# Sync-engine issue order for second-half x loads and output stores in a four-stage conditional residual kernel

A Trainium2 kernel in raw Bass, reviewed for correctness before it was run.

## The reference

~~~python
import numpy as np
import jax
import jax.numpy as jnp
def _softmax(x, axis=-1):
    return jax.nn.softmax(x, axis=axis)
def _gelu(x):
    return jax.nn.gelu(x, approximate=True)
def _silu(x):
    return jax.nn.silu(x)
def _sigmoid(x):
    return jax.nn.sigmoid(x)
def _layernorm(x, axis=-1, eps=1e-05):
    m = jnp.mean(x, axis=axis, keepdims=True)
    v = jnp.var(x, axis=axis, keepdims=True)
    return (x - m) / jnp.sqrt(v + eps)
def _scatter_add(tgt, idx, src, axis=0):
    return tgt.at[idx].add(src)
def _segment_sum(src, seg, n):
    return jax.ops.segment_sum(src, seg, n)
kernel_name = 'mk_cond_resid_d4_seqx_r2_d2f28e'
def setup_inputs(seed: int=0):
    np.random.seed(seed)
    _w = jnp.asarray
    def _rec_inputs():
        import jax
        import jax.numpy as jnp
        _rk = jax.random.key(seed)
        x = -0.0001546 + 1 * jax.random.normal(jax.random.fold_in(_rk, 1), (8, 512, 512), jnp.float32)
        _lenS = 512 - jax.random.randint(jax.random.fold_in(_rk, 7), (8,), 0, max(1, 512 // 4) + 1, jnp.int32)
        _lenS2 = 512 - jax.random.randint(jax.random.fold_in(_rk, 8), (8,), 0, max(1, 512 // 4) + 1, jnp.int32)
        itok_B_1_98 = jax.random.randint(jax.random.fold_in(_rk, 11), (8,), 1, 99, jnp.int32)
        itok_B_0_7 = jax.random.randint(jax.random.fold_in(_rk, 12), (8,), 0, 8, jnp.int32)
        fside_BxSxS_0 = 4.13588e-05 + 0.999923 * jax.random.normal(jax.random.fold_in(_rk, 13), (8, 512, 512), jnp.float32)
        itok_B_18_1004 = jax.random.randint(jax.random.fold_in(_rk, 14), (8,), 18, 1005, jnp.int32)
        itok_B_0_30 = jax.random.randint(jax.random.fold_in(_rk, 15), (8,), 0, 31, jnp.int32)
        return (x, itok_B_1_98, itok_B_0_7, fside_BxSxS_0, itok_B_18_1004, itok_B_0_30)
    x, itok_B_1_98, itok_B_0_7, fside_BxSxS_0, itok_B_18_1004, itok_B_0_30 = _rec_inputs()
    def _L0_cond_setup():
        import jax, jax.numpy as jnp
        import numpy as np
        B = 128
        D = 512
        K = 100
        key = jax.random.key(seed)
        kx, kt, ks = jax.random.split(key, 3)
        x = jax.random.normal(kx, (B, D, D), dtype=jnp.float32)
        T = jax.random.normal(kt, (K, D, D), dtype=jnp.float32)
        fwd_steps = jax.random.randint(ks, (B,), 1, K + 1, dtype=jnp.int64)
        return {'x': x, 'fwd_steps': fwd_steps, 'T': T}
    _L0_cond_all = _L0_cond_setup()
    _L0_cond_in = {k: v for k, v in _L0_cond_all.items() if k in ('T',)}
    del _L0_cond_all
    def _L1_cond_setup():
        import jax, jax.numpy as jnp
        import numpy as np
        S, O, H = (8, 512, 512)
        B, N = (32, 256)
        key = jax.random.key(seed)
        k1, k2, k3, k4 = jax.random.split(key, 4)
        x = jax.random.normal(k1, (B, N, H), dtype=jnp.float32)
        subject_id = jax.random.randint(k2, (B,), 0, S)
        wbound = jnp.sqrt(2.0 / 6.0) * jnp.sqrt(3.0 / H)
        weight = jax.random.uniform(k3, (S, O, H), minval=-wbound, maxval=wbound, dtype=jnp.float32)
        bbound = 1.0 / jnp.sqrt(H)
        bias = jax.random.uniform(k4, (S, O), minval=-bbound, maxval=bbound, dtype=jnp.float32)
        return {'x': x, 'subject_id': subject_id, 'weight': weight, 'bias': bias}
    _L1_cond_all = _L1_cond_setup()
    _L1_cond_in = {k: v for k, v in _L1_cond_all.items() if k in ('weight', 'bias')}
    del _L1_cond_all
    def _L2_cond_setup():
        import jax, jax.numpy as jnp
        import numpy as np
        B, L1, L2, DIN, DOUT, H = (8, 512, 512, 512, 512, 16)
        DH = DOUT // H
        SCALE = 1.0 / np.sqrt(DH).astype(np.float32)
        key = jax.random.key(seed)
        ks = jax.random.split(key, 13)
        s = 0.02
        return {'seq1': jax.random.normal(ks[0], (B, L1, DIN), jnp.float32), 'seq2': jax.random.normal(ks[1], (B, L2, DIN), jnp.float32), 'seq_len1': jax.random.randint(ks[2], (B,), 1, L1 + 1, jnp.int32), 'Wq': jax.random.normal(ks[3], (DIN, DOUT), jnp.float32) * s, 'bq': jnp.zeros((DOUT,), jnp.float32), 'Wk': jax.random.normal(ks[4], (DIN, DOUT), jnp.float32) * s, 'bk': jnp.zeros((DOUT,), jnp.float32), 'Wv': jax.random.normal(ks[5], (DIN, DOUT), jnp.float32) * s, 'bv': jnp.zeros((DOUT,), jnp.float32), 'Wo': jax.random.normal(ks[6], (DOUT, DOUT), jnp.float32) * s, 'bo': jnp.zeros((DOUT,), jnp.float32), 'b_prev': jax.random.normal(ks[7], (1, 1, DIN), jnp.float32) * s, 'b_self': jax.random.normal(ks[8], (1, 1, DIN), jnp.float32) * s}
    _L2_cond_all = _L2_cond_setup()
    _L2_cond_in = {k: v for k, v in _L2_cond_all.items() if k in ('Wq', 'bq', 'Wk', 'bk', 'Wv', 'bv', 'Wo', 'bo', 'b_prev', 'b_self')}
    del _L2_cond_all
    def _L3_cond_setup():
        import jax, jax.numpy as jnp
        import numpy as np
        C, I, O = (32, 512, 512)
        B, T = (64, 256)
        key = jax.random.key(seed)
        kx, kc, kw, kb = jax.random.split(key, 4)
        x = jax.random.normal(kx, (B, T, I), dtype=jnp.float32)
        cat_ids = jax.random.randint(kc, (B,), 0, C)
        W = 0.02 * jax.random.normal(kw, (C, I, O), dtype=jnp.float32)
        b = jnp.zeros((C, O), dtype=jnp.float32)
        return {'x': x, 'cat_ids': cat_ids, 'W': W, 'b': b}
    _L3_cond_all = _L3_cond_setup()
    _L3_cond_in = {k: v for k, v in _L3_cond_all.items() if k in ('W', 'b')}
    del _L3_cond_all
    return {'x': x, 'itok_B_1_98': itok_B_1_98, 'itok_B_0_7': itok_B_0_7, 'fside_BxSxS_0': fside_BxSxS_0, 'itok_B_18_1004': itok_B_18_1004, 'itok_B_0_30': itok_B_0_30, 'L0_cond_T': _L0_cond_in['T'], 'L1_cond_weight': _L1_cond_in['weight'], 'L1_cond_bias': _L1_cond_in['bias'], 'L2_cond_Wq': _L2_cond_in['Wq'], 'L2_cond_bq': _L2_cond_in['bq'], 'L2_cond_Wk': _L2_cond_in['Wk'], 'L2_cond_bk': _L2_cond_in['bk'], 'L2_cond_Wv': _L2_cond_in['Wv'], 'L2_cond_bv': _L2_cond_in['bv'], 'L2_cond_Wo': _L2_cond_in['Wo'], 'L2_cond_bo': _L2_cond_in['bo'], 'L2_cond_b_prev': _L2_cond_in['b_prev'], 'L2_cond_b_self': _L2_cond_in['b_self'], 'L3_cond_W': _L3_cond_in['W'], 'L3_cond_b': _L3_cond_in['b']}
def reference(x, itok_B_1_98, itok_B_0_7, fside_BxSxS_0, itok_B_18_1004, itok_B_0_30, L0_cond_T, L1_cond_weight, L1_cond_bias, L2_cond_Wq, L2_cond_bq, L2_cond_Wk, L2_cond_bk, L2_cond_Wv, L2_cond_bv, L2_cond_Wo, L2_cond_bo, L2_cond_b_prev, L2_cond_b_self, L3_cond_W, L3_cond_b):
    import jax
    import jax.numpy as jnp
    def _L0_cond_ref(x, fwd_steps, T):
        import jax, jax.numpy as jnp
        import numpy as np
        B = 128
        D = 512
        K = 100
        Tb = T[fwd_steps - 1]
        return jnp.einsum('bij,bjk->bik', Tb, x)
    def _L1_cond_ref(x, subject_id, weight, bias):
        import jax, jax.numpy as jnp
        import numpy as np
        S, O, H = (8, 512, 512)
        B, N = (32, 256)
        W = weight[subject_id]
        b = bias[subject_id]
        y = jnp.einsum('bnh,boh->bno', x, W) + b[:, None, :]
        return y
    def _L2_cond_ref(seq1, seq2, seq_len1, Wq, bq, Wk, bk, Wv, bv, Wo, bo, b_prev, b_self):
        import jax, jax.numpy as jnp
        import numpy as np
        B, L1, L2, DIN, DOUT, H = (8, 512, 512, 512, 512, 16)
        DH = DOUT // H
        SCALE = 1.0 / np.sqrt(DH).astype(np.float32)
        b, l1, _ = seq1.shape
        l2 = seq2.shape[1]
        query = seq2 + b_self
        key = jnp.concatenate([seq1 + b_prev, seq2 + b_self], 1)
        value = jnp.concatenate([seq1, seq2], 1)
        q = (query @ Wq + bq).reshape(b, l2, H, DH).transpose(0, 2, 1, 3)
        k = (key @ Wk + bk).reshape(b, l1 + l2, H, DH).transpose(0, 2, 1, 3)
        v = (value @ Wv + bv).reshape(b, l1 + l2, H, DH).transpose(0, 2, 1, 3)
        score_prev = jnp.einsum('bhqd,bhkd->bhqk', q, k[:, :, :l1]) * SCALE
        score_self = (q * k[:, :, l1:]).sum(-1, keepdims=True) * SCALE
        mask = jnp.arange(l1)[None, :] < seq_len1[:, None]
        score_prev = jnp.where(mask[:, None, None, :], score_prev, -jnp.inf)
        score = jnp.concatenate([score_prev, score_self], -1)
        weights = jax.nn.softmax(score, axis=-1)
        attn = jnp.einsum('bhqk,bhkd->bhqd', weights[..., :-1], v[:, :, :l1])
        attn = attn + weights[..., -1:] * v[:, :, l1:]
        attn = attn.transpose(0, 2, 1, 3).reshape(b, l2, H * DH)
        return attn @ Wo + bo
    def _L3_cond_ref(x, cat_ids, W, b):
        import jax, jax.numpy as jnp
        import numpy as np
        C, I, O = (32, 512, 512)
        B, T = (64, 256)
        selected_W = W[cat_ids]
        selected_b = b[cat_ids]
        if x.ndim == 2:
            return jnp.einsum('bi,bio->bo', x, selected_W) + selected_b
        return jnp.einsum('bti,bio->bto', x, selected_W) + selected_b[:, None, :]
    x = x + _L0_cond_ref(x, itok_B_1_98, L0_cond_T)
    x = x + _L1_cond_ref(x, itok_B_0_7, L1_cond_weight, L1_cond_bias)
    x = x + _L2_cond_ref(x, fside_BxSxS_0, itok_B_18_1004, L2_cond_Wq, L2_cond_bq, L2_cond_Wk, L2_cond_bk, L2_cond_Wv, L2_cond_bv, L2_cond_Wo, L2_cond_bo, L2_cond_b_prev, L2_cond_b_self)
    x = x + _L3_cond_ref(x, itok_B_0_30, L3_cond_W, L3_cond_b)
    return x
_drawn_inputs = setup_inputs
def setup_inputs(seed=0):
    import zlib
    import numpy as np
    out = dict(_drawn_inputs(seed))
    spreads = {'L2_cond_bq': (0.0, 0.1),
     'L2_cond_bk': (0.0, 2.0),
     'L2_cond_bv': (0.0, 2.0),
     'L2_cond_bo': (0.0, 2.0),
     'L3_cond_b': (0.0, 2.0)}
    factors = {'L1_cond_bias': 59.167, 'L2_cond_b_prev': 64.0, 'L2_cond_b_self': 8.0}
    for name, (base, spread) in spreads.items():
        noise = np.random.default_rng([zlib.crc32(name.encode()), seed]).standard_normal(out[name].shape)
        drawn = base * np.exp(spread * noise) if base else spread * noise
        out[name] = jnp.asarray(drawn.astype(out[name].dtype))
    for name, factor in factors.items():
        out[name] = (out[name] * factor).astype(out[name].dtype)
    return out
~~~

## The kernel before

This version passed the check below.

Parts that the change does not touch are left out, as marked.

~~~python
from contextlib import ExitStack
import concourse.bass as bass
from concourse import mybir
F32 = mybir.dt.float32
F32R = mybir.dt.float32r
I32 = mybir.dt.int32
ALU = mybir.AluOpType
ACT = mybir.ActivationFunctionType
AX = mybir.AxisListType
P = 128
B = 8
D = 512
C = D // P
DH = 32
G = 4
HG = P // DH
SCALE = float(DH) ** -0.5
MASKED = -1e30
ROW_MASK = 3 * DH
ROW_MAX = 3 * DH + 1
K_MAX = 3 * DH + 1
K_ALL = 3 * DH + 2
RAW_SETUP = 4
RAW_L0 = 3
RAW_BODY = 6
UNITS_L0 = C
UNITS_BODY = 9 * C
U_L1, U_PROJ0, U_V, U_PROJ, U_L0 = 0, C, 2 * C, 3 * C, 6 * C
UNIT_Q, UNIT_K, UNIT_KSELF, UNIT_VSELF = range(4)
TILES = 2 * C
def build(nc, x_blk, xT, Tt, w1_blk, b1, seqT, wq, wk, wv, wo, bq, bk, bv, bo, b_prev, b_self,
          w3_blk, b3, steps, subjects, lengths, cats, consts, iota, out):
    with ExitStack() as ctx:
        def sb(name, shape, dt=F32):
            return ctx.enter_context(nc.sbuf_tensor(name, shape, dt))
        def sem(name):
            return ctx.enter_context(nc.semaphore(name))
        wq_s = sb("wq_s", [P, 2, C, D], F32R)
        wk_s = sb("wk_s", [P, 2, C, D], F32R)
        wv_s = sb("wv_s", [P, 2, C, D], F32R)
        wo_s = sb("wo_s", [P, 2, C, D], F32R)
        kst = sb("kst", [P, 2, HG, D], F32R)
        qst = sb("qst", [P, 2, HG, D], F32R)
        x1h, x1l = kst[:, 0], qst[:, 0]
        ts_s = sb("ts_s", [P, 2, C, D], F32R)
        x2_s = sb("x2_s", [P, 2, C, D], F32R)
        at_s = sb("at_s", [P, 2, C, D], F32R)
        xres = sb("xres", [P, C, D])
        wblk = sb("wblk", [P, 2, 2, D], F32R)
        raw = sb("raw", [P, C, D])
        v_sb = sb("v_sb", [P, C, D])
        probs = sb("probs", [P, 2, 2, D])
        q_f = sb("q_f", [P, D])
        q_hi = sb("q_hi", [P, D], F32R)
        q_lo = sb("q_lo", [P, D], F32R)
        k_hi = sb("k_hi", [P, D], F32R)
        k_lo = sb("k_lo", [P, D], F32R)
        vself = sb("vself", [P, 2, D])
        nself = sb("nself", [P, D])
        negm = sb("negm", [P, D], F32R)
        mx_rep = negm[:, :].bitcast(F32)
        num = sb("num", [P, D])
        den = sb("den", [P, D])
        mx = sb("mx", [P, C, HG])
        cst = sb("cst", [P, 2 * P + DH])
        ident, blocks, ones = cst[:, 0:P], cst[:, P:2 * P], cst[:, 2 * P:]
        bcol = sb("bcol", [P, 7, C])
        BQ, BKSELF, BK, BV, BO, B1, B3 = range(7)
        bvec = sb("bvec", [P, 2, C])
        bvs = sb("bvs", [P, 2, C, 2], F32R)
        idx = sb("idx", [1, 3, B], I32)
        len_i = sb("len_i", [B, 1], I32)
        len_f = sb("len_f", [B, 1])
        masks = nc.dram_tensor("masks", (B + 1, D), F32, kind="Internal").ap()
        gb = [ctx.enter_context(nc.psum_tensor(f"gb{n}", [P, D], F32)) for n in range(2)]
        sc = [ctx.enter_context(nc.psum_tensor(f"sc{n}", [P, 2, D], F32)) for n in range(2)]
        pv = ctx.enter_context(nc.psum_tensor("pv", [P, D], F32))
        dn = ctx.enter_context(nc.psum_tensor("dn", [P, D], F32))
        idx_in, consts_in = sem("idx_in"), sem("consts_in")
        mask_made, mask_kept = sem("mask_made"), sem("mask_kept")
        w_hi, w_lo = sem("w_hi"), sem("w_lo")
        bias_mm, bias_ready = sem("bias_mm"), sem("bias_ready")
        raw_in = [sem(f"raw_in{s}") for s in range(C)]
        w1_hi, w1_lo = sem("w1_hi"), sem("w1_lo")
        xb_hi, xb_lo = sem("xb_hi"), sem("xb_lo")
        w3_hi, w3_lo = sem("w3_hi"), sem("w3_lo")
        t_hi, t_lo = sem("t_hi"), sem("t_lo")
        sq_hi, sq_lo = sem("sq_hi"), sem("sq_lo")
        gemm_ready = sem("gemm_ready")
        x1_sum, x1_hi, x1_lo = sem("x1_sum"), sem("x1_hi"), sem("x1_lo")
        x2_part, x2_sum, x2_hi, x2_lo = sem("x2_part"), sem("x2_sum"), sem("x2_hi"), sem("x2_lo")
        x3_sum, x3_hi, x3_lo = sem("x3_sum"), sem("x3_hi"), sem("x3_lo")
        out_ready, out_kept = sem("out_ready"), [sem(f"out_kept{m}") for m in range(C)]
        b1_in, b3_in = sem("b1_in"), sem("b3_in")
        q_ready, qhi_ready, q_split = sem("q_ready"), sem("qhi_ready"), sem("q_split")
        prod_ready, vself_ready, v_ready = sem("prod_ready"), sem("vself_ready"), sem("v_ready")
        khi_ready, k_split = sem("khi_ready"), sem("k_split")
        qst_in = [sem(f"qst_in{s}") for s in range(2)]
        kst_in = [sem(f"kst_in{s}") for s in range(2)]
        s_ready, red_ready = sem("s_ready"), sem("red_ready")
        mxrep_ready, mt_ready = sem("mxrep_ready"), sem("mt_ready")
        ss_ready, nself_ready = sem("ss_ready"), sem("nself_ready")
        negm_ready, negm_in = sem("negm_ready"), sem("negm_in")
        arg_ready, eself_ready, wself_ready = sem("arg_ready"), sem("eself_ready"), sem("wself_ready")
        probs_ready, probs_used = sem("probs_ready"), sem("probs_used")
        taken = sem("taken")
        den_ready, num_ready = sem("den_ready"), sem("num_ready")
        recip_ready, norm_ready, at_hi, at_lo = sem("recip_ready"), sem("norm_ready"), sem("at_hi"), sem("at_lo")
        def wait(eng, s, value):
            if not (isinstance(value, int) and value <= 0):
                eng.wait_ge(s, value)
        def units(i):
            return UNITS_L0 + UNITS_BODY * i
        def raws(i):
            return RAW_SETUP + RAW_L0 + RAW_BODY * i
        def raw_shared(w, n):
            return n, RAW_L0 + w + 1
        def raw_l0(i, n):
            return n % C, (0 if isinstance(i, int) and i == 0 else raws(i - 1) + 2) + n // C + 1
        def raw_w1(i, m):
            return m, raws(i) + 1
        def raw_seq(i, kc):
            return kc, raws(i) + 2
        def raw_w3(i, m, last):
            return m, raws(i) + (3 if last else RAW_BODY)
        def q_filled(i, g):
            return 16 * ((2 * i + g // 2 + 1) * 3 * HG + (1 if g % 2 else i + 1))
        def k_filled(i, g):
            return 16 * ((2 * i + g // 2 + 1) * 3 * HG + i + 1 + (1 if g % 2 else i + 1))
        def cols(m):
            return slice(P * m, P * m + P)
        block = ctx.enter_context(nc.Block())
        @block.sync
        def _(sp):
            def flat(src):
                return src.rearrange("a p n -> (a p) n")
            def load(src, slot_count, used, value):
                slot, _ = slot_count
                wait(sp, used, value)
                sp.dma_start(raw[:, slot], src).then_inc(raw_in[slot], 16)
            def index(which, i, least, most):
                return sp.value_load(idx[0:1, which, bass.ds(i, 1)], min_val=least, max_val=most)
            def load_t(i, used, value):
                t = index(0, i, 1, 100) - 1
                for n in range(C):
                    load(flat(Tt[bass.ds(t, 1), n]), raw_l0(i, n), used, value + n + 1 if used else 0)
            def load_x(i, first, second):
                for n in (tuple(range(C, 2 * C)) if first else ()) + ((8, 10, 9, 11) if second else ()):
                    m = (n - C) // 2
                    src = flat((x_blk if n % 2 == 0 else xT)[bass.ds(i, 1), m])
                    if n < 2 * C:
                        load(src, raw_l0(i, n), t_lo, C * i + n - C + 1)
                    else:
                        load(src, raw_l0(i, n), (xb_lo, x1_lo)[n % 2], C * i + m - 2 + 1)
            def load_w1(i):
                s = index(1, i, 0, 7)
                wait(sp, x2_part, C * i)
                sp.dma_start(bcol[:, B1], flat(b1[bass.ds(s, 1)])).then_inc(b1_in, 16)
                for m in range(C):
                    if isinstance(i, int) and i == 0:
                        load(flat(w1_blk[bass.ds(s, 1), m]), raw_w1(i, m), w_lo, 1 + 3 * C + m + 1)
                    else:
                        load(flat(w1_blk[bass.ds(s, 1), m]), raw_w1(i, m), w3_lo, C * (i - 1) + m + 1)
            def fill(stack, s, parts, filled):
                for n, part in parts:
                    for h in range(HG):
                        sp.dma_start(stack[DH * n:DH * n + DH, s, h].bitcast(F32),
                                     part[DH * h:DH * h + DH, :].bitcast(F32)).then_inc(filled, 16)
            def fill_row(stack, row, s, source, filled):
                sp.dma_start(stack[row:row + 1, s].bitcast(F32),
                             source.rearrange("a (o n) -> a o n", o=1).to_broadcast([1, HG, D])).then_inc(filled, 16)
            def fill_q(i, g):
                s = g % 2
                sp.wait_ge(qhi_ready, G * i + g + 1)
                if g == 0:
                    sp.wait_ge(x2_sum, C * (i + 1))
                if g == 0 or g == 1 and isinstance(i, int) and i == 0:
                    fill_row(qst, ROW_MASK, s, masks[B:B + 1, :], qst_in[s])
                fill(qst, s, ((0, q_hi), (2, q_hi)), qst_in[s])
                sp.wait_ge(q_split, G * i + g + 1)
                fill(qst, s, ((1, q_lo),), qst_in[s])
            def fill_k(i, g):
                s = g % 2
                if g < 2:
                    fill_row(kst, ROW_MASK, s, masks[bass.ds(i, 1), :], kst_in[s])
                if g == 0 or g == 1 and isinstance(i, int) and i == 0:
                    fill_row(kst, ROW_MAX, s, masks[B:B + 1, :], kst_in[s])
                sp.wait_ge(khi_ready, G * i + g + 1)
                fill(kst, s, ((0, k_hi), (1, k_hi)), kst_in[s])
                sp.wait_ge(k_split, G * i + g + 1)
                fill(kst, s, ((2, k_lo),), kst_in[s])
            def load_seq(i, kc):
                load(flat(seqT[bass.ds(i, 1), kc]), raw_seq(i, kc), w1_lo, C * i + kc + 1)
            def body(i, last):
                for kc in range(2, C):
                    load_seq(i, kc)
                fill_q(i, 0)
                fill_k(i, 0)
                if not last:
                    load_t(i + 1, sq_lo, C * i)
                for g in range(1, G):
                    fill_q(i, g)
                    fill_k(i, g)
                if not last:
                    load_x(i + 1, True, True)
                c = index(2, i, 0, 31)
                wait(sp, out_ready, C * i)
                sp.dma_start(bcol[:, B3], flat(b3[bass.ds(c, 1)])).then_inc(b3_in, 16)
                for m in range(C):
                    used, value = ((sq_lo, C * i + m + 1) if last
                                   else ((xb_lo, x1_lo)[m % 2], C * (i + 1) + 2 + m // 2 + 1))
                    load(flat(w3_blk[bass.ds(c, 1), m]), raw_w3(i, m, last), used, value)
                if not last:
                    load_w1(i + 1)
                for m in range(C):
                    if m == C - 1 and not last:
                        load_seq(i + 1, 0)
                        load_seq(i + 1, 1)
                    if m == 0:
                        continue
                    sp.wait_ge(out_ready, C * i + m + 1)
                    for block_m in ((1, 0) if m == 1 else (m,)):
                        sp.dma_start(flat(out[bass.ds(i, 1), block_m]), xres[:, block_m]).then_inc(out_kept[block_m], 16)
            for which, src in enumerate((steps, subjects, cats)):
                sp.dma_start(idx[0:1, which, :], src).then_inc(idx_in, 16)
            sp.wait_ge(idx_in, 3 * 16)
            load_t(0, None, 0)
            load_x(0, True, False)
            for dst, src in ((len_i[:, :], lengths), (xres[0:B, 0, :], iota), (cst[:, :], consts),
                             (bvec[:, 0, :], b_self), (bvec[:, 1, :], b_prev),
                             (bcol[:, BQ], bq), (bcol[:, BKSELF], bk), (bcol[:, BK], bk),
                             (bcol[:, BV], bv), (bcol[:, BO], bo)):
                sp.dma_start(dst, src).then_inc(consts_in, 16)
            load_x(0, False, True)
            for w, src in enumerate((wq, wk, wv, wo)):
                for n in range(C):
                    load(src[n], raw_shared(w, n), *((w_lo, 1 + C * (w - 1) + n + 1) if w
                                                     else ((xb_lo, x1_lo)[n % 2], 2 + n // 2 + 1)))
            sp.wait_ge(mask_made, 3)
            sp.dma_start(masks[0:B, :], xres[0:B, 1, :]).then_inc(mask_kept, 16)
            sp.dma_start(masks[B:B + 1, :], xres[0:1, 2, :]).then_inc(mask_kept, 16)
            load_w1(0)
            load_seq(0, 0)
            load_seq(0, 1)
            sp.wait_ge(mask_kept, 32)
            body(0, False)
            with sp.Fori(1, B - 1) as i:
                body(i, False)
            body(B - 1, True)
            for m in range(C):
                sp.wait_ge(out_kept[m], 16 * B)
        @block.tensor
        def _(pe):
            def product(dst, lhs, rhs, start, stop):
                pe.matmul(dst, lhs(0), rhs(0), start=start, stop=False)
                pe.matmul(dst, lhs(0), rhs(1), start=False, stop=False)
                return pe.matmul(dst, lhs(1), rhs(0), start=False, stop=stop)
            def chunk(m, kc, lhs, rhs, emptied, bank=None):
                if kc == 0:
                    wait(pe, *emptied)
                last = product(gb[m % 2][:, :] if bank is None else bank, lhs, rhs, kc == 0, kc == C - 1)
                if kc == C - 1:
                    last.then_inc(gemm_ready, 1)
            def l0(i, m, kc, before):
                if kc == 0:
                    pe.wait_ge(xb_lo, C * i + m + 1)
                if m == 0:
                    pe.wait_ge(t_lo, C * i + kc + 1)
                chunk(m, kc, lambda h: wblk[:, m % 2, h, cols(kc)], lambda h: ts_s[:, h, kc],
                      before[m] if m < 2 else (x1_sum, C * i + m - 1))
            def l1(i, m, kc):
                if kc == 0:
                    pe.wait_ge(w1_lo, C * i + m + 1)
                if m == 0:
                    pe.wait_ge(x1_lo, C * i + kc + 1)
                first = isinstance(i, int) and i == 0
                chunk(m, kc, lambda h: wblk[:, m % 2, h, cols(kc)], lambda h: (x1h, x1l)[h][:, kc],
                      (x2_part, C * i + m - 1) if m >= 2 else
                      (x1_sum, m + 3) if first else (out_ready, C * (i - 1) + m + 3))
            def projection(i, g, m, kc):
                if g == 0 and m == UNIT_Q:
                    pe.wait_ge(sq_lo, C * i + kc + 1)
                if g == 0 and m == UNIT_K:
                    pe.wait_ge(x2_lo, C * i + kc + 1)
                w = (wq_s, wk_s, wk_s, wv_s)[m]
                rhs = x2_s if m == UNIT_K else ts_s
                if m < 2:
                    emptied = ((x2_part, C * i + m + 3) if g == 0 else (v_ready, C * i + m + 3) if g == 1
                               else ((prod_ready, vself_ready)[m], G * i + g))
                else:
                    emptied = (qhi_ready, k_split)[m % 2], G * i + g + 1
                chunk(m, kc, lambda h: w[:, h, kc, cols(g)], lambda h: rhs[:, h, kc], emptied)
            def values(i, m, kc):
                chunk(m, kc, lambda h: x2_s[:, h, kc, cols(m)], lambda h: wv_s[:, h, kc],
                      (v_ready, C * i + m - 1) if m >= 2 else ((prod_ready, vself_ready)[m], G * i + 1))
            def l2_out(i, last, m, kc):
                if m == 0:
                    pe.wait_ge(at_lo, G * i + kc + 1)
                chunk(m, kc, lambda h: wo_s[:, h, kc, cols(m)], lambda h: at_s[:, h, kc],
                      (probs_ready, TILES * G * (i + 1)) if m >= 2 else
                      ((prod_ready, vself_ready)[m], G * i + G) if last else (x1_sum, C * (i + 1) + m + 3),
                      sc[m - 2][:, 0] if m >= 2 else None)
            def l3(i, m, kc):
                if kc == 0:
                    pe.wait_ge(w3_lo, C * i + m + 1)
                if m == 0:
                    pe.wait_ge(x3_lo, C * i + kc + 1)
                chunk(m, kc, lambda h: wblk[:, m % 2, h, cols(kc)], lambda h: x2_s[:, h, kc],
                      (out_ready, C * i + m - 1) if m >= 2 else (x3_sum, C * i + m + 1))
            def out_order(step):
                for m, kc in ([(m, kc) for m in range(C) for kc in range(C - 1) if m or kc]
                              + [(m, C - 1) for m in range(C)]):
                    step(m, kc)
            def l3_order(step):
                for m, kc in ([(0, 0), (1, 0), (0, 1), (1, 1), (0, 2), (0, 3), (1, 2), (1, 3)]
                              + [(m, kc) for m in range(2, C) for kc in range(C)]):
                    step(m, kc)
            def score_tile(t, lhs, rhs):
                for j in range(2):
                    mm = pe.matmul(sc[t % 2][:, j], lhs(j), rhs(j), start=True, stop=True)
                mm.then_inc(s_ready, 1)
            def body(i, last):
                for m in range(C):
                    for kc in range(C):
                        l1(i, m, kc)
                for m in range(C):
                    for kc in range(C):
                        projection(i, 0, m, kc)
                for m in range(C):
                    for kc in range(C):
                        values(i, m, kc)
                def max_tile(g, t):
                    slot, group, c, h0 = g % 2, G * i + g, t // 2, 2 * (t % 2)
                    if t == 0:
                        pe.wait_ge(qst_in[slot], q_filled(i, g))
                        pe.wait_ge(kst_in[slot], k_filled(i, g))
                    if t < 2:
                        wait(pe, probs_ready, TILES * group - 1 + t)
                        if g == 0:
                            wait(pe, x3_sum, C * i)
                    else:
                        pe.wait_ge(red_ready, TILES * group + t - 1)
                    score_tile(t, lambda j: qst[0:K_MAX, slot, h0 + j, cols(c)],
                               lambda j: kst[0:K_MAX, slot, h0 + j, :])
                for g in range(G):
                    slot, group = g % 2, G * i + g
                    before_l0 = ((prod_ready, G * i + G), (vself_ready, G * i + G))
                    def beside(n):
                        if g < G - 1:
                            projection(i, g + 1, n // C, n % C)
                        elif not last:
                            l0(i + 1, n // C, n % C, before_l0)
                    def self_scores():
                        pe.wait_ge(prod_ready, group + 1)
                        wait(pe, taken, group)
                        pe.matmul(dn[:, :], blocks, q_f[:, :], start=True, stop=True).then_inc(ss_ready, 1)
                    if g == 0:
                        for n in range(3):
                            beside(n)
                        self_scores()
                        max_tile(0, 0)
                    done = 3 if g == 0 else 0
                    for t, chunks in enumerate((0, 1, 1, 1, 1, 1, 1, 1) if g == 0 else (0, 1, 0, 1, 1, 1, 1, 3)):
                        if t:
                            max_tile(g, t)
                        for n in range(done, done + chunks):
                            beside(n)
                        done += chunks
                        if t == 2 and g:
                            self_scores()
                    pe.wait_ge(mxrep_ready, group + 1)
                    for c in range(C):
                        mm = pe.transpose(pv[:, cols(c)], mx_rep[:, cols(c)], ident)
                    mm.then_inc(mt_ready, 1)
                    for n in range(done, 14):
                        beside(n)
                    def prob_scores(t):
                        c, h0 = t // 2, 2 * (t % 2)
                        score_tile(t, lambda j: kst[0:K_ALL, slot, h0 + j, cols(c)],
                                   lambda j: qst[0:K_ALL, slot, h0 + j, :])
                    pe.wait_ge(negm_in, 16 * (group + 1))
                    pe.wait_ge(nself_ready, group + 1)
                    if g == 0:
                        pe.wait_ge(v_ready, C * i + C)
                    for t in range(2):
                        pe.wait_ge(red_ready, TILES * group + TILES - 1 + t)
                        prob_scores(t)
                    for n in range(14, 16):
                        beside(n)
                    for t in range(TILES):
                        c, h0 = t // 2, 2 * (t % 2)
                        if t == TILES - 1:
                            if g < G - 1:
                                max_tile(g + 1, 0)
                            else:
                                l2_out(i, last, 0, 0)
                        pe.wait_ge(probs_ready, TILES * group + t + 1)
                        for j in range(2):
                            row = DH * (h0 + j)
                            pe.matmul(pv[row:row + DH, :], v_sb[:, c, P * g + row:P * g + row + DH], probs[:, t % 2, j],
                                      start=(c == 0), stop=(c == C - 1), tile_position=(0, row))
                        for j in range(2):
                            row = (DH * (h0 + j) + P // 2) % P
                            mm = pe.matmul(dn[row:row + DH, :], ones, probs[:, t % 2, j], start=(c == 0),
                                           stop=(c == C - 1), tile_position=(0, row))
                        mm.then_inc(probs_used, 1)
                        if t + 2 < TILES:
                            prob_scores(t + 2)
                out_order(lambda m, kc: l2_out(i, last, m, kc))
                l3_order(lambda m, kc: l3(i, m, kc))
            for m in range(C):
                for kc in range(C):
                    l0(0, m, kc, ((x1_sum, 0), (x1_sum, 0)))
            for n, w in enumerate((wq_s, wk_s)):
                pe.wait_ge(w_lo, 1 + (n + 1) * C)
                for m in range(C):
                    for kc in range(C):
                        mm = product((pv, dn)[n][:, 2 * m:2 * m + 2], lambda h: w[:, h, kc, cols(m)],
# ... lines 419 to 427 left out
        def _(act):
            def hi(dst, slot_count, ready):
                slot, count = slot_count
                act.wait_ge(raw_in[slot], 16 * count)
                act.activation(dst, raw[:, slot], ACT.Copy).then_inc(ready, 1)
            def evacuate(dst, i, unit, bias, ready):
                act.wait_ge(gemm_ready, units(i) + unit + 1)
                act.activation(dst, gb[unit % 2][:, :], ACT.Identity, bias=bias).then_inc(ready, 1)
            def project_qk(i, g, first):
                evacuate(q_f[:, :], i, first + UNIT_Q, bcol[:, BQ, g:g + 1], q_ready)
                evacuate(q_hi[:, :], i, first + UNIT_Q, bcol[:, BQ, g:g + 1], qhi_ready)
                evacuate(k_hi[:, :], i, first + UNIT_K, bcol[:, BK, g:g + 1], khi_ready)
            def project_v(i, g, first):
                act.wait_ge(gemm_ready, units(i) + first + UNIT_VSELF + 1)
                wait(act, num_ready, G * i + g - 1)
                act.activation(vself[:, g % 2], gb[UNIT_VSELF % 2][:, :], ACT.Copy).then_inc(vself_ready, 1)
            def take_results(i, g):
                group = G * i + g
                act.wait_ge(probs_used, TILES * group + TILES)
                wait(act, at_lo, group)
                half = P // 2
                act.activation(den[0:half, :], dn[half:P, :], ACT.Copy)
                act.activation(den[half:P, :], dn[0:half, :], ACT.Copy)
                act.activation(num[:, :], pv[:, :], ACT.Copy).then_inc(taken, 1)
            def body(i, last):
# ... lines 453 to 467 left out
                for g in range(G):
                    group, first = G * i + g, U_PROJ + C * g
                    if g:
                        take_results(i, g - 1)
                    if g == G - 1 and not last:
                        hi(wblk[:, 1, 0], raw_l0(i + 1, C + 2), xb_hi)
                    act.wait_ge(ss_ready, group + 1)
                    wait(act, den_ready, group)
                    act.activation(nself[:, :], dn[:, :], ACT.Copy, scale=-1.0).then_inc(nself_ready, 1)
                    if g < G - 1:
                        project_qk(i, g + 1, first)
                    elif not last:
                        for m in range(2, C):
                            act.wait_ge(gemm_ready, units(i) + U_L0 + m - 1)
# ... lines 482 to 485 left out
                    for t in range(TILES):
                        act.wait_ge(s_ready, 2 * TILES * group + TILES + t + 1)
                        wait(act, probs_used, TILES * group + t - 1)
                        act.activation(probs[:, t % 2], sc[t % 2][:, :, :], ACT.Exp, scale=SCALE
                                       ).then_inc(probs_ready, 1)
                        if t == 1 and g < G - 1:
                            project_v(i, g + 1, first)
                        if t == 2:
                            act.wait_ge(arg_ready, group + 1)
                            act.activation(nself[:, :], nself[:, :], ACT.Exp, scale=SCALE).then_inc(eself_ready, 1)
                        if g == G - 2 and 0 <= t - 3 < C and not last:
                            hi(ts_s[:, 0, t - 3], raw_l0(i + 1, t - 3), t_hi)
                    if g == G - 2 and not last:
                        hi(wblk[:, 0, 0], raw_l0(i + 1, C), xb_hi)
                take_results(i, G - 1)
# ... lines 501 to 504 left out
                for m in range(C):
                    act.wait_ge(x3_sum, C * i + m + 1)
                    act.activation(x2_s[:, 0, m], xres[:, m], ACT.Copy).then_inc(x3_hi, 1)
                for m in range(2, C):
                    act.wait_ge(gemm_ready, units(i) + u_out + C + m - 1)
# ... lines 510 to 526 left out
        def _(pool):
            def lo(dst, hi_part, slot, hi_ready, count, ready):
                pool.wait_ge(hi_ready, count)
                pool.tensor_tensor(dst, raw[:, slot], hi_part.bitcast(F32), ALU.subtract).then_inc(ready, 1)
            def x_lo_block(i, m):
                lo(wblk[:, m % 2, 1], wblk[:, m % 2, 0], (2 * m) % C, xb_hi, C * i + m + 1, xb_lo)
# ... lines 533 to 541 left out
            def body(i, last):
# ... lines 543 to 552 left out
                for g in range(G):
# ... lines 554 to 556 left out
                    if g < G - 1:
                        split_q(i, g + 1)
                    elif not last:
                        x_lo_block(i + 1, 1)
                        x_lo_block(i + 1, 2)
# ... lines 562 to 566 left out
                    pool.tensor_tensor(vself[:, g % 2], vself[:, g % 2], nself[:, :], ALU.mult
                                       ).then_inc(wself_ready, 1)
                    if g == G - 2 and not last:
                        x_lo_block(i + 1, 0)
                add_self(i, G - 1)
# ... lines 572 to 580 left out
        def _(dve):
            def lo(dst, hi_part, slot, hi_ready, count, ready):
                dve.wait_ge(hi_ready, count)
                dve.tensor_tensor(dst, raw[:, slot], hi_part.bitcast(F32), ALU.subtract).then_inc(ready, 1)
            def split(src, hi_part, lo_part, summed, hi_ready, lo_ready, count):
                dve.wait_ge(summed, count)
# ... lines 587 to 599 left out
            def sum_x2(i, m):
                wait(dve, out_kept[m], 16 * i)
                dve.wait_ge(gemm_ready, units(i) + U_L1 + m + 1)
                dve.scalar_tensor_tensor(out=xres[:, m], in0=gb[m % 2][:, :], scalar=bcol[:, B1, m:m + 1],
                                         in1=x1h[:, m].bitcast(F32), op0=ALU.add, op1=ALU.add).then_inc(x2_part, 1)
                dve.wait_ge(x2_part, C * i + m + 1)
                dve.tensor_tensor(xres[:, m], xres[:, m], x1l[:, m].bitcast(F32), ALU.add).then_inc(x2_sum, 1)
                split(xres[:, m], x2_s[:, 0, m], x2_s[:, 1, m], x2_sum, x2_hi, x2_lo, C * i + m + 1)
            def add_to_xres(unit, m, bias, ready, bank=None):
                dve.wait_ge(gemm_ready, unit + m + 1)
                dve.scalar_tensor_tensor(out=xres[:, m], in0=gb[m % 2][:, :] if bank is None else bank, scalar=bcol[:, bias, m:m + 1],
                                         in1=xres[:, m], op0=ALU.add, op1=ALU.add).then_inc(ready, 1)
            def self_product(i, g, first):
                dve.wait_ge(gemm_ready, units(i) + first + UNIT_KSELF + 1)
                dve.wait_ge(q_split, G * i + g + 1)
                dve.scalar_tensor_tensor(out=q_f[:, :], in0=gb[UNIT_KSELF % 2][:, :], scalar=bcol[:, BKSELF, g:g + 1],
# ... lines 616 to 634 left out
            def body(i, last):
# ... lines 636 to 641 left out
                for g in range(G):
                    group, first = G * i + g, U_PROJ + C * g
                    wait(dve, mxrep_ready, group)
                    for t in range(TILES):
# ... lines 646 to 649 left out
                    dve.tensor_copy(mx_rep.rearrange("p (a d) -> p a d", d=DH),
                                    mx[:, :, :].rearrange("p c (h o) -> p (c h) o", o=1)
                                    .to_broadcast([P, C * HG, DH])).then_inc(mxrep_ready, 1)
                    if g == G - 1 and not last:
                        sum_x1(i + 1, 0, l0_unit)
                    dve.wait_ge(mt_ready, group + 1)
# ... lines 656 to 658 left out
                    if g < G - 1:
                        split_k(i, g + 1)
                        self_product(i, g + 1, first)
                    elif not last:
                        sum_x1(i + 1, 1, l0_unit)
                        split_x1(i + 1, 0)
                        split_x1(i + 1, 1)
                    if g:
                        normalise(i, g - 1)
                    if g == G - 2 and not last:
                        for kc in range(C):
                            t_lo_block(i + 1, kc)
                    if g == G - 1 and not last:
                        for m in range(2, C):
                            sum_x1(i + 1, m, l0_unit)
# ... lines 674 to 678 left out
                for m in range(C + 1):
                    if m < C:
                        add_to_xres(u_o, m, BO, x3_sum, sc[m - 2][:, 0] if m >= 2 else None)
                    if m:
                        dve.wait_ge(x3_hi, C * i + m)
                        dve.tensor_tensor(x2_s[:, 1, m - 1], xres[:, m - 1], x2_s[:, 0, m - 1].bitcast(F32),
                                          ALU.subtract).then_inc(x3_lo, 1)
                dve.wait_ge(b3_in, 16 * (i + 1))
                for m in range(C):
                    add_to_xres(u_o + C, m, B3, out_ready)
            for kc in range(C):
                t_lo_block(0, kc)
# ... lines 691 to 694 left out
            dve.tensor_copy(len_f[:, :], len_i[:, :]).then_inc(mask_made, 1)
            dve.memset(xres[0:1, 2, :], 1.0).then_inc(mask_made, 1)
            dve.wait_ge(mask_made, 2)
            dve.tensor_scalar(xres[0:B, 1, :], xres[0:B, 0, :], len_f[:, 0:1], MASKED, ALU.is_ge, ALU.mult
                              ).then_inc(mask_made, 1)
            dve.wait_ge(w_hi, 1)
# ... lines 701 to 715 left out
def kernel(**inputs):
# ... lines 717 to 730 left out
    data = {
# ... lines 732 to 743 left out
        "iota": np.tile(np.arange(D, dtype=np.float32), (B, 1)),
# ... lines 745 to 747 left out
    for name, a in data.items():
        a = np.ascontiguousarray(a)
        arrays[f"in_{name}"] = a
        args.append(nc.dram_tensor(f"in_{name}", a.shape, mybir.dt.from_np(a.dtype), kind="ExternalInput").ap())
    out = nc.dram_tensor("out_t", (B, C, P, D), F32, kind="ExternalOutput").ap()
# ... lines 753 to 756 left out
~~~

## The change

The sync queue's program is restated so that its order can be read directly. `load_x` builds its list from two halves, each paired with the flag that asks for it, and the literal chunk numbers become multiples of `C`. The store loop at the end of each trip becomes a table of how many `out_ready` counts to await and which blocks to store then, with the next trip's first two sequence chunks loaded ahead of the last wait. The DMAs, gates and queue order are meant to stay those of the version before.

~~~diff
--- before.py
+++ after.py
@@ -144,9 +144,10 @@
                 t = index(0, i, 1, 100) - 1
                 for n in range(C):
                     load(flat(Tt[bass.ds(t, 1), n]), raw_l0(i, n), used, value + n + 1 if used else 0)
             def load_x(i, first, second):
-                for n in (tuple(range(C, 2 * C)) if first else ()) + ((8, 10, 9, 11) if second else ()):
+                halves = ((range(C, 2 * C), first), ((2 * C, 2 * C + 2, 2 * C + 1, 2 * C + 3), second))
+                for n in [n for half, wanted in halves if wanted for n in half]:
                     m = (n - C) // 2
                     src = flat((x_blk if n % 2 == 0 else xT)[bass.ds(i, 1), m])
                     if n < 2 * C:
                         load(src, raw_l0(i, n), t_lo, C * i + n - C + 1)
@@ -211,17 +212,15 @@
                                    else ((xb_lo, x1_lo)[m % 2], C * (i + 1) + 2 + m // 2 + 1))
                     load(flat(w3_blk[bass.ds(c, 1), m]), raw_w3(i, m, last), used, value)
                 if not last:
                     load_w1(i + 1)
-                for m in range(C):
-                    if m == C - 1 and not last:
+                for ready, stored in ((2, (1, 0)), (3, (2,)), (4, (3,))):
+                    if ready == C and not last:
                         load_seq(i + 1, 0)
                         load_seq(i + 1, 1)
-                    if m == 0:
-                        continue
-                    sp.wait_ge(out_ready, C * i + m + 1)
-                    for block_m in ((1, 0) if m == 1 else (m,)):
-                        sp.dma_start(flat(out[bass.ds(i, 1), block_m]), xres[:, block_m]).then_inc(out_kept[block_m], 16)
+                    sp.wait_ge(out_ready, C * i + ready)
+                    for m in stored:
+                        sp.dma_start(flat(out[bass.ds(i, 1), m]), xres[:, m]).then_inc(out_kept[m], 16)
             for which, src in enumerate((steps, subjects, cats)):
                 sp.dma_start(idx[0:1, which, :], src).then_inc(idx_in, 16)
             sp.wait_ge(idx_in, 3 * 16)
             load_t(0, None, 0)
~~~

## The check

The check is the build for the chip, then a run in the instruction-level simulator with its race detector on. The run must end, and the outputs must be finite and agree with the reference within bounds. The ways it can end:

A. it passes
B. a data race: two accesses to the same memory (SBUF, PSUM or DRAM) that nothing orders, a PSUM bank conflict among them
C. a semaphore race: a wait that different increments can meet, or an increment or clear that is not ordered with a wait and can change what the wait sees
D. deadlock or hang: instructions wait on each other for ever, whether the build finds the cycle, the simulator stops, or the run times out
E. NaN or inf turns up in an output or on the way
F. wrong values: finite, but they differ from the reference by more than the check allows
G. a read of memory that was never written or still holds another tile's data, or an access out of bounds
H. the build refuses the kernel: no space, an operand or instruction that the hardware rules do not allow, or a check of the builder such as low-precision accumulation
I. the chip stops the program with an error

## The review, before the run

Only Python that runs while the sync queue is built has changed. The question is whether the emitted sequence of waits and DMAs differs from the version that passed.

**Load order in `load_x`.** `C = D // P` is 4. The second half `(2 * C, 2 * C + 2, 2 * C + 1, 2 * C + 3)` is therefore 8, 10, 9, 11, the old literal. The first half is `range(C, 2 * C)`, so 4 to 7. The comprehension filters on `wanted` before walking `half`, so (True, False), (False, True) and (True, True) give 4 entries, 4 entries, and 8 entries with the first half leading. These are the old lists in the old order.

**Gates of these loads.** For 8 and 10, `m` is 2 and 3, and the waits are `xb_lo` at `C * i` + 1 and + 2. For 9 and 11 they are `x1_lo` at the same counts. Slots are 0, 2, 1, 3. The order matters because a wait on `x1_lo` would hold back chunk 10 if 9 came first. It is kept.

**Counts on `raw_in`.** Per slot, trip i issues the remaining w1 and seq loads, then T at `raws(i)` + 3, x at + 4 and + 5, w3 at + 6, and the next w1 at + 7, which is `raws(i + 1) + 1`. The edit adds and drops no load, so `RAW_BODY = 6` still holds, and each slot sees its loads in ascending count.

**Store loop, unrolled.**
- Before: m = 0 only continues. m = 1 waits `C * i + 2` and stores 1, then 0. m = 2 waits `C * i + 3` and stores 2. m = 3 loads seq 0 and 1 unless last, waits `C * i + 4` and stores 3.
- After: `(2, (1, 0))`, `(3, (2,))`, `(4, (3,))` with `sp.wait_ge(out_ready, C * i + ready)` give the same waits and stores. `ready == C` is true only in the third row, so the seq loads stay after store 2 and before the last wait.

**Stores against writers of `xres`.** DVE raises `out_ready` once per block in order 0 to 3, four per trip. Count `C * i + 2` covers blocks 0 and 1, + 3 covers block 2, and + 4 covers block 3. No store leads its producer.

**Reuse of `xres` after the store.** `sum_x2` waits `out_kept[m]` at `16 * i`. The inner loop variable `m` now indexes the DRAM block, the SBUF block and the semaphore alike, as `block_m` did. Each `out_kept[m]` gets 16 per trip, 128 over the eight trips, which meets the final `16 * B`.

**Deadlock.** The two seq loads wait on `w1_lo` at `C * (i + 1)` + 1 and + 2 after `load_w1(i + 1)` has been issued, exactly as before. In the last trip `not last` drops them, as it did.

**Names and scope.** `ready`, `stored` and `halves` collide with nothing in the sync function. The reuse of `m` follows the w3 loop, which has finished with it. `first`, `second` and `last` are Python booleans, and `ready` is a plain int compared with `C`, so no test falls on a loop register. The comprehension's `n` is private, and the `for n` outside takes its values.

**Loop register.** Inside `Fori`, `C * i + ready` replaces `C * i + m + 1`. The value is equal with one constant addition fewer, and the same form already occurs as `C * i + C` in the PE body.

**Shapes, dtypes, PSUM, numerics.** No operand, tile, bank or engine instruction is touched. Reads of never-written memory and arithmetic cannot change.

The place that deserves least trust is the position of `load_seq(i + 1, 0)` and `load_seq(i + 1, 1)` in the store loop, since one row earlier or later would alter what the in-order queue blocks on. The test `ready == C` puts it where `m == C - 1` did.

Chances: A 0.97, B 0.005, C 0.005, D 0.01, E 0.001, F 0.004, G 0.001, H 0.003, I 0.001.

Forecast: A.

## The result

The version passed the check.

## Which parts matter

Each of these was run through the same check:

- the change without its part at lines 148 to 148 (from `for n in (tuple(range(C, 2 * C)) if first else ()) + ((8, 10, 9, 11) i`) of the kernel before: passed the check
- the change without its part at lines 215 to 223 (from `for m in range(C):`) of the kernel before: passed the check

## Why

The edit restates Python that runs while the sync queue is built. It holds because both restated loops yield the same DMAs and waits in the same order. The version passed, and so did two variants that each keep the old text of one part, at lines 148 and 215 to 223. The old and new forms of each part are therefore interchangeable under this check.

**Load order in `load_x`.** With `C` = 4, `range(C, 2 * C)` is 4 to 7, and the second half is 8, 10, 9, 11, the old literal. `if wanted` is tested before `for n in half`, so a half that was not asked for adds nothing. The setup calls `load_x(0, True, False)` and `load_x(0, False, True)` get four loads each. `load_x(i + 1, True, True)` gets eight, first half leading.

Counts per slot depend on this. In trip 0 of L0, a slot takes T as load 1, first-half x as 2 and second-half x as 3. The four shared weights bring it to 7, which is `raws(0)`. W1 is 8, the sequence chunk 9, the next T 10, the next x 11 and 12, W3 13 and the next W1 14, which is `raws(1)` + 1. Omitting a second-half load would leave its consumer waiting on `raw_in` for a count that the slot's next load would have to bring. By the printed gates that next load, a `wq` chunk in setup or W3 in a trip, itself waits on the `xb_lo` or `x1_lo` count that comes after the missing chunk is consumed, so the queue would deadlock (not run).

**Output stores.** DVE raises `out_ready` in the `add_to_xres(u_o + C, m, B3, out_ready)` loop, blocks 0 to 3, four per trip. The row `(2, (1, 0))` waits `C * i + 2`, which covers blocks 0 and 1. The rows with 3 and 4 cover blocks 2 and 3. A first row of `(1, (1, 0))` would read block 1 of `xres` with nothing ordering it after DVE's last add, a data race (not run).

**Reuse of `xres`.** `sum_x2` opens with `wait(dve, out_kept[m], 16 * i)`. The new inner `m` picks the DRAM block, the SBUF block and the semaphore together. Each semaphore gets 16 per trip, 128 over eight trips, which is the closing wait `16 * B`. Using the wrong index for `out_kept` could let DVE overwrite a block still being stored, or leave a wait that is never met (not run).

**The sequence loads.** `ready == C` holds only in the third row. The loads stay after the store of block 2 and before the wait `C * i + 4`, and they follow `load_w1(i + 1)`, whose data feed the `w1_lo` count they await. Without `not last`, the last trip would ask `w1_lo` for 33, while PE's waits on it in `l1` end at 32, and would index `seqT` at block 8 (not run).

Not settled: no listing of emitted instructions was compared, so identity of the two streams is read from the code. No timing is shown. The passes also do not say whether another position of the sequence loads would be safe.

## On a chip

No chip run is shown. By the code, the DMAs and waits are those of the earlier version, so the edit should add no new exposure. The skill page "DMA: Bandwidth & Descriptors" warns that two DMAs in flight on one semaphore can satisfy a wait early. Each DMA completion semaphore in the touched code, `out_kept[m]` and `raw_in[slot]`, belongs to one block or slot whose reuse is gated, though some of the consumer lines behind those gates are left out above.

## The review in hindsight

The forecast was right. The deciding step was unrolling the store loop before and after into explicit waits and stores, and finding that `ready == C` falls in the same row as `m == C - 1`. Listing `load_x` for its three flag combinations did the same for the other half. The two variants with one part left out agree with treating these as separate, equivalent rewrites.

There is one small slip. The review says that trip i "issues the remaining w1 and seq loads". The body opens with `for kc in range(2, C):` around `load_seq(i, kc)`, and no W1 load of that trip remains there: `load_w1(0)` runs in setup and `load_w1(i + 1)` in the trip before. The counts that follow in the review are correct for every trip but the last, which loads no T or x and takes W3 at `raws(i)` + 3, so the conclusion is unaffected.

## What to carry to other kernels

When a change only restates a loop that issues DMAs, write out both sequences of waits and DMAs for the first, middle and last trip and compare them entry by entry. Then recount increments per semaphore against the largest wait, and check that one index still selects the source, the destination and the semaphore together. Give each build-time test such as `ready == C` its numeric value, and confirm that it compares plain integers and not a loop register.
